# A change to a kernel

A Trainium2 kernel in raw Bass. Each change is traced through the code before it is run; then its result is given, and at the end why.

## The inputs

The reference program's inputs, by name, type and shape:

~~~text
x: float32 [3125, 256]
src: int32 [50000]
dst: int32 [50000]
edge_weight: float32 [50000]
L0_gnn_fc_w: float32 [3, 256, 256]
L0_gnn_fc_b: float32 [3, 256]
L0_gnn_ch_w: float32 [3, 4, 64, 64]
L0_gnn_ch_b: float32 [3, 4, 64]
L0_gnn_mlp_w: float32 [256, 768]
L0_gnn_mlp_b: float32 [256]
L0_ffn_gamma: float32 [256]
L0_ffn_beta: float32 [256]
L0_ffn_Wr: float32 [256, 8]
L0_ffn_br: float32 [8]
L0_ffn_W1: float32 [8, 256, 512]
L0_ffn_b1: float32 [8, 512]
L0_ffn_W2: float32 [8, 512, 256]
L0_ffn_b2: float32 [8, 256]
L1_gnn_Wp: float32 [256, 20]
L1_gnn_bp: float32 [20]
L1_gnn_gp: float32 [20]
L1_gnn_betap: float32 [20]
L1_gnn_Wk: float32 [400, 256]
L1_gnn_bk: float32 [256]
L1_gnn_gk: float32 [256]
L1_gnn_betak: float32 [256]
L1_gnn_We: float32 [512, 1]
L1_gnn_be: float32 [1]
L1_gnn_Wn: float32 [256, 256]
L1_gnn_bn: float32 [256]
L1_gnn_W_ih: float32 [768, 256]
L1_gnn_W_hh: float32 [768, 256]
L1_gnn_b_ih: float32 [768]
L1_gnn_b_hh: float32 [768]
L1_gnn_g_ln: float32 [256]
L1_gnn_beta_ln: float32 [256]
L1_gnn_Wc: float32 [512, 256]
L1_gnn_bc: float32 [256]
L1_gnn_gc: float32 [256]
L1_gnn_betac: float32 [256]
L1_ffn_attention_mask: float32 [8, 1, 1, 128]
L1_ffn_wr: float32 [256, 1]
L1_ffn_br: float32 [1]
L1_ffn_w1: float32 [256, 1024]
L1_ffn_b1: float32 [1024]
L1_ffn_w2: float32 [1024, 256]
L1_ffn_b2: float32 [256]
~~~

## The kernel

This version passes the check below. Parts that the changes do not touch are left out, as marked.

~~~python
from contextlib import ExitStack
import concourse.bass as bass
import numpy as np
from concourse import mybir
F32 = mybir.dt.float32
BF16 = mybir.dt.bfloat16
I32 = mybir.dt.int32
ALU = mybir.AluOpType
ACT = mybir.ActivationFunctionType
AX = mybir.AxisListType
P = 128
N, D, E = 3125, 256, 50000
KC = D // P
NT = -(-N // P)
NP = NT * P
ET = 392
EP = ET * P
IG = 4
NI = 416
IP = NI // IG
L = 3
C, DH = 4, 64
NE, H = 8, 512
KD = 20
ND = KD + 1
KCH = 111
NS = 32
G = 4
NG = NI // G
UG = 8
# ... lines 31 to 33 left out
UT = 4
# ... lines 35 to 48 left out
    def sb(self, name, shape, dt=F32):
        return self.stack.enter_context(self.nc.sbuf_tensor(f"{self.name}_{name}", shape, dt))
    def ps(self, name, shape=(P, 512)):
        return self.stack.enter_context(self.nc.psum_tensor(f"{self.name}_{name}", list(shape), F32))
    def sem(self, name):
        handle = self.nc.alloc_semaphore(f"{self.name}_{name}")
        USED.append(handle)
        return handle
    def block(self):
        return self.stack.enter_context(self.nc.Block())
def wait(eng, sem, value):
    if not (isinstance(value, int) and value <= 0):
        eng.wait_ge(sem, value)
class Steps:
    def __init__(self, eng, sem):
        self.eng, self.sem, self.n = eng, sem, 0
# ... lines 65 to 74 left out
        for body, lag in stages:
# ... lines 76 to 90 left out
def each(eng, body, count, unroll):
    pipeline(eng, [(body, 0)], count, unroll)
def at(i):
    return bass.ds(i, 1)
def tile_of(t, i, width=None):
    return t[:, at(i), 0:width or t.shape[2]].rearrange("p a d -> p (a d)")
def group(table, i):
    return table[:, bass.ds(i * G, G)]
def flat_places(nc, engine, table, first, n, largest):
    return nc.values_load_multi_w_load_instructions(
        table[:, bass.ds(first, n)], engines=(engine,), min_val=0, max_val=largest,
        skip_runtime_bounds_check_because="they are made from clamped tiles")[1]
def stat(mean_rstd, t, n):
    return mean_rstd[:, at(t), n:n + 1].rearrange("p a b -> p (a b)")
def bcast(vector, rows):
    return vector.rearrange("(a n) -> a n", a=1).to_broadcast((rows, vector.shape[0]))
def constants(nc, top):
    k = {}
    k["ident"] = top.sb("ident", [P, P])
    k["iota"] = top.sb("iota", [P, P])
    k["ones"] = top.sb("ones", [P, P])
    k["eps"] = top.sb("eps", [P, 1])
    with Phase(nc, "const") as ph:
        made, ready = ph.sem("made"), ph.sem("ready")
        block = ph.block()
# ... lines 116 to 143 left out
        none = ph.sb("none", [P, cols])
        place = ph.sb("place", [P, cols])
        place_i = ph.sb("place_i", [P, cols], I32)
        count = ph.sb("count", [P, NT])
        total = ph.sb("total", [P, NT])
        start = ph.sb("start", [P, NT])
        zero = ph.sb("zero", [P, NT])
        below = ph.sb("below", [P, P])
        slot = ph.sb("slot", [P, 1], I32)
# ... lines 153 to 158 left out
        loaded, own, pool_own = ph.sem("loaded"), ph.sem("own"), ph.sem("pool_own")
# ... lines 160 to 162 left out
        copied, stored, issued = ph.sem("copied"), ph.sem("stored"), ph.sem("issued")
        block = ph.block()
        rows = lambda a: a.rearrange("(p c) -> p c", p=P)
# ... lines 166 to 266 left out
def degrees_and_items(nc, t, k, edges, g, tile_row):
    with Phase(nc, "items") as ph:
        cols = EP // P
        B = 14
# ... lines 271 to 284 left out
        w = {n: ph.sb(n, [P, IG, NT]) for n in ("past", "hot", "pick")}
# ... lines 286 to 290 left out
        places = ph.sb("places", [1, NI])
# ... lines 292 to 294 left out
        s = {n: ph.sem(n) for n in ("loaded", "own", "hot", "used", "deg", "root", "cnt", "idx", "gathered", "recf",
                                    "turned", "table", "row_out", "row_in", "rooted", "const", "rowmade")}
        block = ph.block()
# ... lines 298 to 309 left out
            step = Steps(dve, s["own"])
# ... lines 311 to 356 left out
            step(dve.tensor_scalar(v["shift"][:, :], v["end"][:, :], -1.0, 0.0, ALU.add, ALU.max))
# ... lines 358 to 372 left out
            step(dve.tensor_tensor_scan(v["cum"][:, :], v["span"][:, :], v["zero"][:, :], 0.0, ALU.add, ALU.add))
            step.done()
            step(dve.tensor_tensor(v["shift"][:, :], v["span"][:, :], v["cum"][:, :], ALU.subtract))
            step.done()
            step(dve.tensor_tensor(v["shift"][:, :], v["shift"][:, :], v["firstf"][:, :], ALU.add))
            step.done()
            wide = (P, IG, NT)
            step(dve.tensor_tensor(w["past"][:, :, :], v["cum"][:, :].unsqueeze(1).to_broadcast(wide),
                                   it["idx"][:, :].unsqueeze(2).to_broadcast(wide), ALU.is_le))
# ... lines 382 to 384 left out
            step(dve.tensor_tensor(w["hot"][:, :, :], v["iota25"][:, :].unsqueeze(1).to_broadcast(wide),
                                   it["tile"][:, :].unsqueeze(2).to_broadcast(wide), ALU.is_equal))
# ... lines 387 to 389 left out
            step(dve.tensor_tensor(w["pick"][:, :, :], w["hot"][:, :, :],
                                   v["shift"][:, :].unsqueeze(1).to_broadcast(wide), ALU.mult))
# ... lines 392 to 429 left out
        def _(act):
            act.wait_ge(s["root"], 1)
            for n in names:
                act.activation(root[n][:, :], root[n][:, :], ACT.Sqrt).then_inc(s["rooted"], 1)
# ... lines 434 to 469 left out
def aggregate(nc, name, k, g, table, width, acc, weights, factors=None):
    S = 4
    with Phase(nc, name) as ph:
        col = ph.sb("col", [P, S, G], I32)
# ... lines 474 to 476 left out
        rows = ph.sb("rows", [P, S, G, width])
        hot = ph.sb("hot", [P, S, G, P])
        out = [ph.ps(f"out{u}") for u in range(2 * G)]
        col_ready, scalars, issued, hot_ready, summed, added, zeroed = (
            ph.sem(n) for n in ("col_ready", "scalars", "issued", "hot_ready", "summed", "added", "zeroed"))
        here = [ph.sem(f"here{u}") for u in range(S)]
        block = ph.block()
        largest = (NT - 1) * acc.shape[2]
        flat = acc[:, :, :].rearrange("p t d -> p (t d)")
# ... lines 486 to 516 left out
                    one_hot = dve.tensor_scalar(hot[:, u, j, :], k["iota"][:, :], dst[:, u, j:j + 1],
                                                wgt[:, u, j:j + 1], ALU.is_equal, ALU.mult)
# ... lines 519 to 546 left out
        stats = ph.sb("stats", [P, NT, 6])
        counted, taken, rooted, done = (ph.sem(n) for n in ("counted", "taken", "rooted", "done"))
        block = ph.block()
# ... lines 550 to 560 left out
        def _(act):
            act.wait_ge(taken, NT)
            act.activation(mean_rstd[:, :, 1], mean_rstd[:, :, 1], ACT.Sqrt, bias=k["eps"][:, 0:1]
                           ).then_inc(rooted, 1)
# ... lines 565 to 572 left out
        zeroed, loaded, diag_in, wide, made, read, bmade, bread = (
            ph.sem(n) for n in ("zeroed", "loaded", "diag_in", "wide", "made", "read", "bmade", "bread"))
        block = ph.block()
# ... lines 576 to 595 left out
        def _(pool):
            pool.memset(diag[:, :, :, :], 0.0).then_inc(zeroed, 1)
# ... lines 598 to 602 left out
                    dve.tensor_scalar(fcb_wide[:, l, c, :], k["ones"][:, :], fcb[:, l, c:c + 1], None, ALU.mult
                                      ).then_inc(wide, 1)
# ... lines 605 to 633 left out
        node = ph.sb("node", [P, UT, D])
        turned = ph.sb("turned", [P, UT, KC, P])
        feat = ph.sb("feat", [P, UT, D])
        row = ph.sb("row", [P, UT, D])
        turn_ps = [ph.ps(f"turn{u}") for u in range(UT)]
        out_ps = [ph.ps(f"out{u}") for u in range(UT)]
        scaled, ready, turn, copied, product, biased, rowed, added = (
            ph.sem(n) for n in ("scaled", "ready", "turn", "copied", "product", "biased", "rowed", "added"))
        stored = [ph.sem(f"stored{u}") for u in range(UT)]
        block = ph.block()
# ... lines 644 to 649 left out
                    dve.tensor_scalar(node[:, u, :], tile_of(x, t), stat(g["stats"], t, 0), stat(g["stats"], t, 1),
                                      ALU.subtract, ALU.mult).then_inc(ready, 1)
# ... lines 652 to 675 left out
            def front(t, b, u):
                if l > 0:
                    wait(act, scaled, t + 1)
                    wait(act, turn, t + 1 - UT)
                    act.activation(node[:, u, :], sums[:, u, :], ACT.Relu).then_inc(ready, 1)
# ... lines 681 to 715 left out
                def body(t, b, u):
                    wait(sp, rowed, t + 1)
                    sp.dma_start(table_t[at(t), :, :].rearrange("a p d -> (a p) d"), row[:, u, :]
                                 ).then_inc(stored[u], 16)
# ... lines 720 to 722 left out
def normalised_columns(nc, name, k, x, stats, xT, score, score_w, score_b, gamma=None, beta=None, add_back=False):
    n = score.shape[2]
    with Phase(nc, name) as ph:
        node = ph.sb("node", [P, UT, D])
        turned = ph.sb("turned", [P, UT, KC, P])
        w = ph.sb("w", [P, KC, n])
        b_wide = ph.sb("b_wide", [P, n])
        affine = ph.sb("affine", [P, 2, KC])
        turn_ps = [ph.ps(f"turn{u}") for u in range(UT)]
        score_ps = [ph.ps(f"score{u}") for u in range(UT)]
        loaded, ready, turn, copied, kept, scored, taken, summed = (
            ph.sem(s) for s in ("loaded", "ready", "turn", "copied", "kept", "scored", "taken", "summed"))
        loads = 2 if gamma is None else 4
        block = ph.block()
# ... lines 737 to 745 left out
        def _(dve):
            def front(t, b, u):
# ... lines 748 to 753 left out
            def back(t, b, u):
                dve.wait_ge(scored, t + 1)
                dve.tensor_tensor(tile_of(score, t), score_ps[u][:, 0:n], b_wide[:, :], ALU.add
                                  ).then_inc(taken, 1)
            dve.wait_ge(loaded, 16 * loads)
            pipeline(dve, [(front, 0), (back, 2)], NT, UT)
            dve.wait_ge(taken, NT)
            if add_back:
                dve.wait_ge(summed, NT)
        @block.scalar
        def _(act):
            act.wait_ge(loaded, 16 * loads)
            def body(t, b, u):
                act.wait_ge(turn, t + 1)
                wait(act, scored, t + 1 - UT)
                wait(act, kept, t + 1 - UT)
                if gamma is None:
                    act.activation(turned[:, u, :, :].rearrange("p c q -> p (c q)"), turn_ps[u][:, 0:D], ACT.Copy
                                   ).then_inc(copied, 1)
                else:
# ... lines 774 to 776 left out
                    ins.then_inc(copied, 1)
            each(act, body, NT, UT)
        @block.gpsimd
        def _(pool):
            def body(t, b, u):
                wait(pool, copied, t + 1)
                pool.tensor_copy(xT[:, :, bass.ds(t * P, P)], turned[:, u, :, :]).then_inc(kept, 1)
            each(pool, body, NT, UT)
            pool.wait_ge(kept, NT)
        @block.tensor
        def _(pe):
            pe.wait_ge(loaded, 16 * loads)
            def front(t, b, u):
                pe.wait_ge(ready, t + 1)
                wait(pe, copied, t + 1 - UT)
                for c in range(KC):
                    tr = pe.transpose(turn_ps[u][:, c * P:(c + 1) * P], node[:, u, c * P:(c + 1) * P],
                                      k["ident"][:, :])
                tr.then_inc(turn, 1)
            def back(t, b, u):
                pe.wait_ge(copied, t + 1)
                wait(pe, taken, t + 1 - UT)
                for c in range(KC):
                    mm = pe.matmul(score_ps[u][:, 0:n], turned[:, u, c, :], w[:, c, :],
                                   start=(c == 0), stop=(c == KC - 1))
                mm.then_inc(scored, 1)
            pipeline(pe, [(front, 0), (back, 1)], NT, UT)
def apply_norm(nc, name, src, stats, out):
    with Phase(nc, name) as ph:
        done = ph.sem("done")
        block = ph.block()
        @block.vector
        def _(dve):
            def body(t, b, u):
                dve.tensor_scalar(tile_of(out, t), tile_of(src, t), stat(stats, t, 0), stat(stats, t, 1),
# ... lines 812 to 820 stand in the diff
        rest = ph.sb("rest", wide)
# ... lines 822 to 865 stand in the diff
        junk = ph.sb("junk", [P, NP])
        before = ph.sb("before", [P, P])
        parts = ph.sb("parts", [P, NT, 4])
        rank = ph.sb("rank", [P, NT])
        out, here, made, zeroed, counted, own = (
            ph.sem(n) for n in ("out", "here", "made", "zeroed", "counted", "own"))
        block = ph.block()
        @block.sync
        def _(sp):
            with nc.allow_non_contiguous_dma(reason="3200 words, once"):
                sp.dma_start(row_dram.rearrange("(t p) -> p t", p=P), weight[:, :, 0]).then_inc(out, 16)
            sp.wait_ge(out, 16)
            sp.dma_start(wide[:, :], bcast(row_dram, P)).then_inc(here, 16)
        @block.gpsimd
        def _(pool):
            pool.affine_select(out=before[:, :], in_=k["ones"][:, :], compare_op=ALU.is_ge, fill=0.0,
                               base=-1, pattern=[[-1, P]], channel_multiplier=1).then_inc(made, 1)
        @block.vector
        def _(dve):
            step = Steps(dve, own)
            dve.memset(parts[:, :, :], 0.0).then_inc(zeroed, 1)
            dve.wait_ge(zeroed, 1)
            dve.wait_ge(here, 16)
            dve.wait_ge(made, 1)
# ... lines 890 to 907 left out
def experts(nc, name, k, xT, x, coef, coef_of, w1, b1, w2, b2, count, gelu):
    FIFTH = 5
    TU = NT // FIFTH
    HALF = TU * P // 2
    HM = H // P
    UNITS = 2 * FIFTH
    with Phase(nc, name) as ph:
        w1_s = ph.sb("w1", [P, 2, KC, H])
        w2_s = ph.sb("w2", [P, 2, HM, D])
        b1_s = ph.sb("b1", [P, 2, HM])
        b2_s = ph.sb("b2", [P, 2, D])
        hidden = ph.sb("hidden", [P, 2, HM, TU * P])
        h_ps = [ph.ps(f"h{j}") for j in range(4)]
        y_ps = [ph.ps(f"y{j}") for j in range(4)]
        product, active, y_done, y_added, biased = (
            ph.sem(n) for n in ("product", "active", "y_done", "y_added", "biased"))
        here = [ph.sem(f"here{j}") for j in range(2)]
        block = ph.block()
# ... lines 926 to 936 left out
        def _(pe):
            def up(i, b, u):
                es, c = divmod(u, FIFTH)
                pe.wait_ge(here[es], (b + 1) * 64)
                for n in range(2 * HM):
                    m, half = divmod(n, 2)
                    wait(pe, active, i * 2 * HM + (n + 1 - 4))
                    for kc in range(KC):
                        mm = pe.matmul(h_ps[n % 4][:, 0:HALF], w1_s[:, es, kc, m * P:(m + 1) * P],
# ... lines 946 to 988 left out
PRE = D + KD + 2
# ... lines 990 to 994 left out
        node = ph.sb("node", [P, UT, D])
        turned = ph.sb("turned", [P, UT, KC, P])
        row = ph.sb("row", [P, UT, T3])
        turn_ps = [ph.ps(f"turn{u}") for u in range(UT)]
        out_ps = [ph.ps(f"out{u}") for u in range(UT)]
        zeroed, set_, loaded, ready, turn, copied, product, biased, taken = (
            ph.sem(n) for n in ("zeroed", "set", "loaded", "ready", "turn", "copied", "product", "biased", "taken"))
# ... lines 1002 to 1006 left out
        def _(pool):
            pool.memset(b_wide[:, :], 0.0).then_inc(zeroed, 1)
            pool.memset(row[:, :, D:T3], 1.0).then_inc(set_, 1)
            pool.wait_ge(set_, 1)
# ... lines 1011 to 1024 left out
            def body(i, b, u):
                wait(sp, biased, i + 1)
                sp.dma_start(table_t[at(i), :, :].rearrange("a p d -> (a p) d"), row[:, u, :]
                             ).then_inc(stored[u], 16)
# ... lines 1029 to 1033 left out
            def front(i, b, u):
                wait(dve, turn, i + 1 - UT)
                dve.tensor_scalar(node[:, u, :], tile_of(x, i), stat(stats, i, 0), stat(stats, i, 1),
                                  ALU.subtract, ALU.mult).then_inc(ready, 1)
# ... lines 1038 to 1047 left out
        def _(act):
            def body(i, b, u):
                act.wait_ge(turn, i + 1)
                wait(act, product, i + 1 - UT)
                act.activation(turned[:, u, :, :].rearrange("p c q -> p (c q)"), turn_ps[u][:, 0:D], ACT.Copy
                               ).then_inc(copied, 1)
            each(act, body, NT, UT)
# ... lines 1055 to 1094 left out
        def _(act):
            act.wait_ge(ready, 1)
            act.activation(var[:, :], var[:, :], ACT.Sqrt, bias=k["eps"][:, 0:1], scale=1.0 / KD).then_inc(rooted, 1)
# ... lines 1098 to 1100 left out
            def run(instruction):
                step(instruction)
                step.done()
# ... lines 1104 to 1124 left out
def kronecker_items(nc, k, t, g, narrow, narrow_table, kron_sum, below_max, item_max):
    with Phase(nc, "kron") as ph:
# ... lines 1127 to 1162 left out
        W = ND + 1
        @block.sync
        def _(sp):
            sp.dma_start(gain[:, :], bcast(t["gk"], P)).then_inc(s["loaded"], 16)
            sp.dma_start(shift[:, :], bcast(t["betak"], P)).then_inc(s["loaded"], 16)
            sp.dma_start(wk[:, :, :], t["Wk"].rearrange("(c p) n -> p c n", c=4)).then_inc(s["loaded"], 16)
# ... lines 1169 to 1202 left out
                def body(i, b, u):
                    act.wait_ge(s["kronT"], i * G + j + 1)
                    act.activation(kronT[:, j, :, :].rearrange("p c q -> p (c q)"), kronT_ps[0:KCH, :], ACT.Copy
                                   ).then_inc(s["kronT_read"], 1)
                return body
            def root(h):
                def body(i, b, u):
                    act.wait_ge(s["taken"], 2 * i + h + 1)
                    act.activation(std[:, h, :], mv[:, h, :, 1:2].rearrange("p a b -> p (a b)"), ACT.Sqrt,
                                   bias=k["eps"][:, 0:1]).then_inc(s["rooted"], 1)
# ... lines 1213 to 1384 left out
        def _(sp):
            sp.dma_start(tiles_i[:, :], bcast(tile_row, P)).then_inc(loaded, 16)
# ... lines 1387 to 1437 left out
        def _(sp):
            for w, name in ((w_ih, "W_ihT"), (w_hh, "W_hhT")):
                sp.dma_start(w[:, :, :], t[name].rearrange("(c p) n -> p c n", p=P)).then_inc(s["loaded"], 16)
            for w, name in ((b_ih, "b_ih"), (b_hh, "b_hh")):
                sp.dma_start(w[:, :], bcast(t[name], P)).then_inc(s["loaded"], 16)
# ... lines 1443 to 1531 left out
def combine(nc, k, t, state, stats, kron_sum, out):
    with Phase(nc, "comb") as ph:
# ... lines 1534 to 1544 left out
        def _(sp):
            sp.dma_start(w[:, :, :], t["Wc"].rearrange("(c p) n -> p c n", p=P)).then_inc(s["loaded"], 16)
            for b, name in ((bias, "bc"), (gain, "g_ln"), (shift, "beta_ln")):
                sp.dma_start(b[:, :], bcast(t[name], P)).then_inc(s["loaded"], 16)
# ... lines 1549 to 1560 left out
            def back(i, b, u):
                dve.wait_ge(s["product"], i + 1)
                dve.tensor_tensor(tile_of(out, i, D), out_ps[u][:, 0:D], bias[:, :], ALU.add).then_inc(s["done"], 1)
# ... lines 1564 to 1566 left out
        def _(pool):
            def body(i, b, u):
                wait(pool, s["turn"], i + 1 - UT)
                pool.tensor_copy(both[:, u, 1, :], tile_of(kron_sum, i)).then_inc(s["second"], 1)
            each(pool, body, NT, UT)
        @block.scalar
        def _(act):
            def body(i, b, u):
                act.wait_ge(s["turn"], i + 1)
                wait(act, s["product"], i + 1 - UT)
                act.activation(turned[:, u, :, :].rearrange("p c q -> p (c q)"), turn_ps[u][:, :], ACT.Copy
                               ).then_inc(s["copied"], 1)
            each(act, body, NT, UT)
        @block.tensor
        def _(pe):
            pe.wait_ge(s["loaded"], 64)
            def front(i, b, u):
# ... lines 1584 to 1586 left out
                for c in range(2 * KC):
                    tr = pe.transpose(turn_ps[u][:, c * P:(c + 1) * P],
                                      both[:, u, c // KC, (c % KC) * P:(c % KC + 1) * P], k["ident"][:, :])
                tr.then_inc(s["turn"], 1)
            def back(i, b, u):
                pe.wait_ge(s["copied"], i + 1)
                wait(pe, s["done"], i + 1 - UT)
                for c in range(2 * KC):
                    mm = pe.matmul(out_ps[u][:, 0:D], turned[:, u, c, :], w[:, c, :],
# ... lines 1596 to 1598 left out
def add_normalised(nc, t, y, stats, x):
    with Phase(nc, "fin") as ph:
        gain = ph.sb("gain", [P, D])
        shift = ph.sb("shift", [P, D])
        tmp = ph.sb("tmp", [P, UT, D])
        loaded, steps, positive, done = (ph.sem(n) for n in ("loaded", "steps", "positive", "done"))
        block = ph.block()
        @block.sync
        def _(sp):
            sp.dma_start(gain[:, :], bcast(t["gc"], P)).then_inc(loaded, 16)
            sp.dma_start(shift[:, :], bcast(t["betac"], P)).then_inc(loaded, 16)
        @block.vector
        def _(dve):
            dve.wait_ge(loaded, 32)
            def front(i, b, u):
                h = tmp[:, u, :]
                wait(dve, done, i + 1 - UT)
                dve.tensor_scalar(h, tile_of(y, i, D), stat(stats, i, 0), stat(stats, i, 1),
                                  ALU.subtract, ALU.mult).then_inc(steps, 1)
                dve.wait_ge(steps, 3 * i + 1)
                dve.tensor_tensor(h, h, gain[:, :], ALU.mult).then_inc(steps, 1)
                dve.wait_ge(steps, 3 * i + 2)
                dve.tensor_tensor(h, h, shift[:, :], ALU.add).then_inc(steps, 1)
            def back(i, b, u):
                dve.wait_ge(positive, i + 1)
                dve.tensor_tensor(tile_of(x, i), tmp[:, u, :], tile_of(x, i), ALU.add).then_inc(done, 1)
# ... lines 1625 to 1627 left out
        def _(act):
            def body(i, b, u):
                act.wait_ge(steps, 3 * (i + 1))
                act.activation(tmp[:, u, :], tmp[:, u, :], ACT.Relu).then_inc(positive, 1)
            each(act, body, NT, UT)
def load_nodes(nc, t, x):
    with Phase(nc, "load") as ph:
        here = ph.sem("here")
        block = ph.block()
        @block.sync
        def _(sp):
            sp.dma_start(x[:, :, :], t["x"].rearrange("(t p) d -> p t d", p=P)).then_inc(here, 16)
            sp.wait_ge(here, 16)
def store_nodes(nc, x, out):
    with Phase(nc, "store") as ph:
        stored = ph.sem("stored")
# ... lines 1644 to 1646 left out
        def _(sp):
            sp.dma_start(out[0:whole * P, :].rearrange("(t p) d -> p t d", p=P), x[:, 0:whole, :]
                         ).then_inc(stored, 16)
            sp.dma_start(out[whole * P:N, :], x[0:N - whole * P, whole, :]).then_inc(stored, 16)
            sp.wait_ge(stored, 32)
def program(nc, t, out, stop=9):
    USED.clear()
    edges = {n: nc.dram_tensor(f"edges_{n}", (EP,), I32 if n != "weight" else F32, kind="Internal").ap()
             for n in ("src", "dst", "weight")}
    tile_row = nc.dram_tensor("tile_row", (NI,), I32, kind="Internal").ap()
# ... lines 1657 to 1662 stand in the diff
        x = top.sb("x", [P, NT, D])
        acc = top.sb("acc", [P, NT, D])
        g = {n: top.sb(n, [P, NI]) for n in ("item_dst", "item_w")}
        g["item_src"] = top.sb("item_src", [P, NI], I32)
        g["item_at"] = {n: top.sb(f"item_at{n}", [1, NI], I32) for n in (D, T3, NS)}
        g["norm_in"] = top.sb("norm_in", [P, NT])
        g["norm_out"] = top.sb("norm_out", [P, NT])
        g["stats"] = top.sb("stats", [P, NT, 2])
        load_nodes(nc, t, x)
        order_edges(nc, t, k, edges)
        degrees_and_items(nc, t, k, edges, g, tile_row)
        with Phase(nc, "gnn0") as ph:
            mix = ph.sb("mix", [P, L + 1, KC, 2 * D])
            bias = ph.sb("bias", [P, L, D])
            channel_bias = ph.sb("channel_bias", [P, L, D])
            mlp_bias = ph.sb("mlp_bias", [P, D])
            first_gnn_weights(nc, t, k, mix, bias, channel_bias, mlp_bias)
            layer_stats(nc, "st0", k, x, g["stats"])
            for l in range(L + 1):
                first_gnn_nodes(nc, l, k, g, x, acc, mix, bias, channel_bias, mlp_bias, table)
                if l < L:
# ... lines 1684 to 1706 stand in the diff
                kron_sum = ph.sb("kron_sum", [P, NT, D])
                edge_w = ph.sb("edge_w", [P, NI])
                factor = ph.sb("factor", [P, NI])
                layer_stats(nc, "st3", k, x, g["stats"])
                with Phase(nc, "items1") as at_items:
                    pre = at_items.sb("pre", [P, NT, PRE - D])
                    narrow = at_items.sb("narrow", [P, NT, NS])
                    below_max = at_items.sb("below_max", [P, NI])
                    item_max = at_items.sb("item_max", [P, NI])
                    second_gnn_nodes(nc, k, t, x, g["stats"], pre, wide_table)
# ... lines 1717 to 1721 left out
                gated_update(nc, k, t, x, g["stats"], att, acc)
                layer_stats(nc, "st4", k, acc, g["stats"])
                combine(nc, k, t, acc, g["stats"], kron_sum, att)
                layer_stats(nc, "st5", k, att, g["stats"])
                add_normalised(nc, t, att, g["stats"], x)
        clear_semaphores(nc)
        if stop >= 4:
            with Phase(nc, "ffn1") as ph:
                xT = ph.sb("xT", [P, KC, NP])
                weight = ph.sb("weight", [P, NT, 1])
                coef = ph.sb("coef", [P, 1, NT])
# ... lines 1733 to 1741 left out
def padded_kronecker(weight, bias):
    rows = np.zeros((4 * KCH, D), np.float32)
# ... lines 1744 to 1778 left out
~~~

## The check

Each version is built for the chip and then run in the instruction-level simulator with its race detector on. The run must end, and the outputs must be finite and agree with the reference within bounds. A version can fail by a data race, a semaphore race, a deadlock, NaN or inf, wrong values, a read of memory that it has not written, or a refusal by the build. The simulator fills memory that was never written with NaN and refuses most reads of bytes that still belong to an earlier tile.

## Change 1, to the kernel above

~~~diff
--- before.py
+++ after.py
@@ -812,9 +812,101 @@
                                   ALU.subtract, ALU.mult).then_inc(done, 1)
             each(dve, body, NT, UT)
             dve.wait_ge(done, NT)
-def route_two(nc, k, logits, coef):
+ST = 2 * NT + NE - 1
+HM = H // P
+def expert_rows(nc, k, t, x, stats, logits, w):
+    with Phase(nc, "rows") as ph:
+        node = ph.sb("node", [P, UT, D])
+        scaled = ph.sb("scaled", [P, UT, D])
+        row = ph.sb("row", [P, UT, D])
+        turned = ph.sb("turned", [P, UT, KC, P])
+        wr = ph.sb("wr", [P, KC, NE])
+        br = ph.sb("br", [P, NE])
+        affine = ph.sb("affine", [P, 2, D])
+        zeros = ph.sb("zeros", [P, D])
+        turn_ps = [ph.ps(f"turn{u}") for u in range(UT)]
+        score_ps = [ph.ps(f"score{u}") for u in range(UT)]
+        loaded, zeroed, ready, gained, rowed, turn, copied, kept, scored, taken = (
+            ph.sem(s) for s in ("loaded", "zeroed", "ready", "gained", "rowed", "turn", "copied", "kept", "scored",
+                                "taken"))
+        block = ph.block()
+        @block.sync
+        def _(sp):
+            with nc.allow_non_contiguous_dma(reason="few words, once"):
+                sp.dma_start(wr[:, :, :], t["Wr"].rearrange("(c p) n -> p c n", p=P)).then_inc(loaded, 16)
+                sp.dma_start(br[:, :], bcast(t["br"], P)).then_inc(loaded, 16)
+            sp.dma_start(affine[:, 0, :], bcast(t["gamma"], P)).then_inc(loaded, 16)
+            sp.dma_start(affine[:, 1, :], bcast(t["beta"], P)).then_inc(loaded, 16)
+            sp.wait_ge(zeroed, 1)
+            sp.dma_start(w["slot_rows"].rearrange("(s p) d -> p s d", p=P),
+                         zeros[:, :].unsqueeze(1).to_broadcast((P, ST, D))).then_inc(w["cleared"], 16)
+            for e in range(NE):
+                sp.dma_start(w["w1"][:, e, :, :], t["W1"][e].rearrange("(c p) n -> p c n", p=P)
+                             ).then_inc(w["here"], 16)
+                sp.dma_start(w["w2"][:, e, :, :], t["W2"][e].rearrange("(m p) n -> p m n", p=P)
+                             ).then_inc(w["here"], 16)
+            sp.dma_start(w["b1"][:, :], bcast(t["b1"].rearrange("e n -> (e n)"), P)).then_inc(w["here"], 16)
+            sp.dma_start(w["b2"][:, :], bcast(t["b2"].rearrange("e n -> (e n)"), P)).then_inc(w["here"], 16)
+            sp.wait_ge(w["cleared"], 16)
+        @block.vector
+        def _(dve):
+            dve.memset(zeros[:, :], 0.0).then_inc(zeroed, 1)
+            def front(i, b, u):
+                wait(dve, gained, i + 1 - UT)
+                dve.tensor_scalar(node[:, u, :], tile_of(x, i), stat(stats, i, 0), stat(stats, i, 1),
+                                  ALU.subtract, ALU.mult).then_inc(ready, 1)
+            def mid(i, b, u):
+                dve.wait_ge(gained, i + 1)
+                wait(dve, turn, i + 1 - UT)
+                wait(dve, kept, i + 1 - UT)
+                dve.tensor_tensor(row[:, u, :], scaled[:, u, :], affine[:, 1, :], ALU.add).then_inc(rowed, 1)
+            def back(i, b, u):
+                dve.wait_ge(scored, i + 1)
+                dve.tensor_tensor(tile_of(logits, i), score_ps[u][:, 0:NE], br[:, :], ALU.add).then_inc(taken, 1)
+            dve.wait_ge(loaded, 64)
+            pipeline(dve, [(back, 3), (front, 0), (mid, 1)], NT, UT)
+            dve.wait_ge(taken, NT)
+        @block.gpsimd
+        def _(pool):
+            pool.wait_ge(loaded, 64)
+            def body(i, b, u):
+                pool.wait_ge(ready, i + 1)
+                wait(pool, rowed, i + 1 - UT)
+                pool.tensor_tensor(scaled[:, u, :], node[:, u, :], affine[:, 0, :], ALU.mult).then_inc(gained, 1)
+            each(pool, body, NT, UT)
+        @block.scalar
+        def _(act):
+            def keep(i, b, u):
+                act.wait_ge(rowed, i + 1)
+                act.activation(tile_of(x, i), row[:, u, :], ACT.Copy).then_inc(kept, 1)
+            def body(i, b, u):
+                act.wait_ge(turn, i + 1)
+                wait(act, scored, i + 1 - UT)
+                act.activation(turned[:, u, :, :].rearrange("p c q -> p (c q)"), turn_ps[u][:, 0:D], ACT.Copy
+                               ).then_inc(copied, 1)
+            pipeline(act, [(body, 1), (keep, 0)], NT, UT)
+            act.wait_ge(kept, NT)
+        @block.tensor
+        def _(pe):
+            pe.wait_ge(loaded, 64)
+            def front(i, b, u):
+                pe.wait_ge(rowed, i + 1)
+                wait(pe, copied, i + 1 - UT)
+                for c in range(KC):
+                    tr = pe.transpose(turn_ps[u][:, c * P:(c + 1) * P], row[:, u, c * P:(c + 1) * P],
+                                      k["ident"][:, :])
+                tr.then_inc(turn, 1)
+            def back(i, b, u):
+                pe.wait_ge(copied, i + 1)
+                wait(pe, taken, i + 1 - UT)
+                for c in range(KC):
+                    mm = pe.matmul(score_ps[u][:, 0:NE], turned[:, u, c, :], wr[:, c, :],
+                                   start=(c == 0), stop=(c == KC - 1))
+                mm.then_inc(scored, 1)
+            pipeline(pe, [(front, 0), (back, 1)], NT, UT)
+def route_two(nc, k, logits, share, slot, places):
     with Phase(nc, "route") as ph:
-        wide = [P, NT, NE]
+        wide, turned = [P, NT, NE], [P, NE, NT]
         left = ph.sb("left", wide)
         best = ph.sb("best", wide)
         hot = [ph.sb(f"hot{j}", wide) for j in range(2)]
@@ -822,44 +914,263 @@
         top = [ph.sb(f"top{j}", [P, NT]) for j in range(2)]
         pick = ph.sb("pick", [P, NT])
         ex = ph.sb("ex", [P, NT])
-        share = [ph.sb(f"share{j}", [P, NT]) for j in range(2)]
-        own, made, diff, exped = ph.sem("own"), ph.sem("made"), ph.sem("diff"), ph.sem("exped")
-        block = ph.block()
-        spread = lambda a: a[:, :].unsqueeze(2).to_broadcast(tuple(wide))
+        both = ph.sb("both", turned)
+        zero = ph.sb("zero", turned)
+        totals = ph.sb("totals", turned)
+        begun = ph.sb("begun", turned)
+        spot = ph.sb("spot", turned)
+        e8 = {n: ph.sb(n, [P, NE]) for n in ("count", "ceil", "tiles", "cum", "cumcount", "shift")}
+        e8_i = ph.sb("e8_i", [P, NE], I32)
+        tile_iota = ph.sb("tile_iota", [P, ST])
+        past = ph.sb("past", [P, ST, NE])
+        expert = ph.sb("expert", [P, ST])
+        offsets = ph.sb("offsets", [P, ST, 3])
+        below = ph.sb("below", [P, P])
+        total_ps = ph.ps("total_ps")
+        within_ps = ph.ps("within_ps")
+        own, made, diff, exped, pairs, summed = (
+            ph.sem(n) for n in ("own", "made", "diff", "exped", "pairs", "summed"))
+        block = ph.block()
+        spread = lambda a: a.unsqueeze(2).to_broadcast(tuple(wide))
+        flat = lambda a: a[:, :, :].rearrange("p e t -> p (e t)")
         @block.gpsimd
         def _(pool):
             pool.iota(left[:, :, :], pattern=[[0, NT], [-1, NE]], base=NE, channel_multiplier=0,
                       allow_small_or_imprecise_dtypes=True).then_inc(made, 1)
+            pool.iota(tile_iota[:, :], pattern=[[1, ST]], base=0, channel_multiplier=0,
+                      allow_small_or_imprecise_dtypes=True).then_inc(made, 1)
+            pool.affine_select(out=below[:, :], in_=k["ones"][:, :], compare_op=ALU.is_ge, fill=0.0,
+                               base=-1, pattern=[[1, P]], channel_multiplier=-1).then_inc(made, 1)
+        @block.tensor
+        def _(pe):
+            pe.wait_ge(made, 3)
+            pe.wait_ge(pairs, 1)
+            pe.matmul(total_ps[:, 0:NE * NT], k["ones"][:, :], flat(both), start=True, stop=True
+                      ).then_inc(summed, 1)
+            pe.matmul(within_ps[:, 0:NE * NT], below[:, :], flat(both), start=True, stop=True
+                      ).then_inc(summed, 1)
         @block.vector
         def _(dve):
             step = Steps(dve, own)
             def run(instruction):
                 step(instruction)
                 step.done()
-            dve.wait_ge(made, 1)
+            dve.wait_ge(made, 3)
             for j, given in enumerate((logits, rest)):
                 run(dve.tensor_reduce(top[j][:, :], given[:, :, :], AX.X, ALU.max))
-                run(dve.tensor_tensor(best[:, :, :], given[:, :, :], spread(top[j]), ALU.is_equal))
+                run(dve.tensor_tensor(best[:, :, :], given[:, :, :], spread(top[j][:, :]), ALU.is_equal))
                 run(dve.tensor_tensor(best[:, :, :], best[:, :, :], left[:, :, :], ALU.mult))
                 run(dve.tensor_reduce(pick[:, :], best[:, :, :], AX.X, ALU.max))
-                run(dve.tensor_tensor(hot[j][:, :, :], best[:, :, :], spread(pick), ALU.is_equal))
+                run(dve.tensor_tensor(hot[j][:, :, :], best[:, :, :], spread(pick[:, :]), ALU.is_equal))
                 if j == 0:
                     run(dve.scalar_tensor_tensor(out=rest[:, :, :], in0=hot[0][:, :, :], scalar=-3.0e38,
                                                  in1=logits[:, :, :], op0=ALU.mult, op1=ALU.add))
+            run(dve.tensor_tensor(both[:, :, :].rearrange("p e t -> p t e"), hot[0][:, :, :], hot[1][:, :, :],
+                                  ALU.add))
+            dve.sem_inc(pairs, 1)
             run(dve.tensor_tensor(pick[:, :], top[1][:, :], top[0][:, :], ALU.subtract))
             dve.sem_inc(diff, 1)
+            run(dve.memset(zero[:, :, :], 0.0))
+            dve.wait_ge(summed, 2)
+            run(dve.tensor_copy(flat(totals), total_ps[:, 0:NE * NT]))
+            run(dve.tensor_tensor_scan(flat(begun), flat(totals), flat(zero), 0.0, ALU.add, ALU.add))
+            run(dve.tensor_tensor(flat(spot), flat(begun), flat(totals), ALU.subtract))
+            run(dve.tensor_tensor(flat(spot), flat(spot), within_ps[:, 0:NE * NT], ALU.add))
+            run(dve.tensor_reduce(e8["count"][:, :], totals[:, :, :], AX.X, ALU.add))
+            run(dve.tensor_scalar(e8["ceil"][:, :], e8["count"][:, :], float(P - 1), None, ALU.add))
+            run(dve.tensor_copy(e8_i[:, :], e8["ceil"][:, :]))
+            run(dve.tensor_scalar(e8_i[:, :], e8_i[:, :], 7, None, ALU.arith_shift_right))
+            run(dve.tensor_copy(e8["tiles"][:, :], e8_i[:, :]))
+            none = zero[:, :, 0:1].rearrange("p e a -> p (e a)")
+            run(dve.tensor_tensor_scan(e8["cum"][:, :], e8["tiles"][:, :], none, 0.0, ALU.add, ALU.add))
+            run(dve.tensor_tensor_scan(e8["cumcount"][:, :], e8["count"][:, :], none, 0.0, ALU.add, ALU.add))
+            run(dve.tensor_tensor(e8["shift"][:, :], e8["cum"][:, :], e8["tiles"][:, :], ALU.subtract))
+            run(dve.scalar_tensor_tensor(out=e8["shift"][:, :], in0=e8["shift"][:, :], scalar=float(P),
+                                         in1=e8["cumcount"][:, :], op0=ALU.mult, op1=ALU.subtract))
+            run(dve.tensor_tensor(e8["shift"][:, :], e8["shift"][:, :], e8["count"][:, :], ALU.add))
+            run(dve.tensor_tensor(spot[:, :, :], spot[:, :, :],
+                                  e8["shift"][:, :].unsqueeze(2).to_broadcast(tuple(turned)), ALU.add))
+            for j in range(2):
+                run(dve.tensor_tensor(best[:, :, :], hot[j][:, :, :], spot[:, :, :].rearrange("p e t -> p t e"),
+                                      ALU.mult))
+                run(dve.tensor_reduce(pick[:, :], best[:, :, :], AX.X, ALU.add))
+                run(dve.tensor_copy(slot[:, :, j:j + 1].rearrange("p t a -> p (t a)"), pick[:, :]))
+            many = (P, ST, NE)
+            run(dve.tensor_tensor(past[:, :, :], e8["cum"][:, :].unsqueeze(1).to_broadcast(many),
+                                  tile_iota[:, :].unsqueeze(2).to_broadcast(many), ALU.is_le))
+            run(dve.tensor_reduce(expert[:, :], past[:, :, :], AX.X, ALU.add))
+            for j, size in enumerate((KC * H, H, D)):
+                run(dve.tensor_scalar(offsets[:, :, j:j + 1].rearrange("p s a -> p (s a)"), expert[:, :],
+                                      float(NE - 1), float(size), ALU.min, ALU.mult))
+            run(dve.tensor_copy(places[:, :], offsets[0:1, :, :].rearrange("p s a -> p (s a)")))
             dve.wait_ge(exped, 1)
+            shares = [share[:, :, j:j + 1].rearrange("p t a -> p (t a)") for j in range(2)]
             run(dve.tensor_scalar(pick[:, :], ex[:, :], 1.0, None, ALU.add))
-            run(dve.reciprocal(share[0][:, :], pick[:, :]))
-            run(dve.tensor_tensor(share[1][:, :], ex[:, :], share[0][:, :], ALU.mult))
-            for j in range(2):
-                run(dve.tensor_tensor(hot[j][:, :, :], hot[j][:, :, :], spread(share[j]), ALU.mult))
-            run(dve.tensor_tensor(coef[:, :, :].rearrange("p e t -> p t e"), hot[0][:, :, :], hot[1][:, :, :],
-                                  ALU.add))
+            run(dve.reciprocal(shares[0], pick[:, :]))
+            run(dve.tensor_tensor(shares[1], ex[:, :], shares[0], ALU.mult))
         @block.scalar
         def _(act):
             act.wait_ge(diff, 1)
             act.activation(ex[:, :], pick[:, :], ACT.Exp).then_inc(exped, 1)
+            act.wait_ge(exped, 1)
+def scatter_rows(nc, xn, slot, slot_rows):
+    with Phase(nc, "scatter") as ph:
+        row = ph.sb("row", [P, UT, D])
+        col = ph.sb("col", [P, UT, 2], I32)
+        ready, issued = ph.sem("ready"), ph.sem("issued")
+        sent = [ph.sem(f"sent{u}") for u in range(UT)]
+        block = ph.block()
+        @block.scalar
+        def _(act):
+            def body(i, b, u):
+                wait(act, sent[u], b * 32)
+                act.activation(col[:, u, :], slot[:, at(i), :].rearrange("p a j -> p (a j)"), ACT.Copy)
+                act.activation(row[:, u, :], tile_of(xn, i), ACT.Copy).then_inc(ready, 1)
+            each(act, body, NT, UT)
+        @block.gpsimd
+        def _(pool):
+            def body(i, b, u):
+                wait(pool, ready, i + 1)
+                pool.sem_inc(issued, 1)
+                for j in range(2):
+                    pool.indirect_dma_start(
+                        out=slot_rows, out_offset=bass.IndirectOffsetOnAxis(ap=col[:, u, j:j + 1], axis=0),
+                        in_=row[:, u, :], in_offset=None).then_inc(sent[u], 16)
+            each(pool, body, NT, UT)
+            for u in range(UT):
+                pool.wait_ge(sent[u], 32 * ((NT - 1 - u) // UT + 1))
+def routed_experts(nc, k, w, places, y_rows):
+    S = 4
+    with Phase(nc, "moe") as ph:
+        row = ph.sb("row", [P, S, D])
+        rowT = ph.sb("rowT", [P, 2, KC, P])
+        biased = ph.sb("biased", [P, 2, H])
+        hidden = ph.sb("hidden", [P, 2, H])
+        hiddenT = ph.sb("hiddenT", [P, 2, HM, P])
+        y = ph.sb("y", [P, S, D])
+        rowT_ps, h_ps, hiddenT_ps, y_ps = ([ph.ps(f"{n}{j}") for j in range(2)]
+                                           for n in ("rowT_ps", "h_ps", "hiddenT_ps", "y_ps"))
+        s = {n: ph.sem(n) for n in ("turned", "copied", "up", "biased", "active", "hturned", "hcopied", "down",
+                                    "done")}
+        here = [ph.sem(f"here{u}") for u in range(S)]
+        stored = [ph.sem(f"stored{u}") for u in range(S)]
+        block = ph.block()
+        slots = w["slot_rows"].rearrange("(s p) d -> s p d", p=P)
+        outs = y_rows.rearrange("(s p) d -> s p d", p=P)
+        w1 = w["w1"][:, :, :, :].rearrange("p e c n -> p (e c n)")
+        w2 = w["w2"][:, :, :, :].rearrange("p e m n -> p (e m n)")
+        LARGEST = (NE - 1) * KC * H
+        @block.sync
+        def _(sp):
+            def load(i, b, u):
+                wait(sp, s["turned"], i + 1 - S)
+                sp.dma_start(row[:, u, :], slots[at(i), :, :].rearrange("a p d -> (a p) d")).then_inc(here[u], 16)
+            def store(i, b, u):
+                sp.wait_ge(s["done"], i + 1)
+                sp.dma_start(outs[at(i), :, :].rearrange("a p d -> (a p) d"), y[:, u, :]).then_inc(stored[u], 16)
+            pipeline(sp, [(load, 0), (store, 5)], ST, S)
+            for u in range(S):
+                sp.wait_ge(stored[u], 16 * ((ST - 1 - u) // S + 1))
+        @block.tensor
+        def _(pe):
+            def turn_row(i, b, u):
+                pe.wait_ge(here[u], (b + 1) * 16)
+                wait(pe, s["copied"], i - 1)
+                for c in range(KC):
+                    tr = pe.transpose(rowT_ps[u % 2][:, c * P:(c + 1) * P], row[:, u, c * P:(c + 1) * P],
+                                      k["ident"][:, :])
+                tr.then_inc(s["turned"], 1)
+            def up(i, b, u):
+                at_w = flat_places(nc, mybir.EngineType.PE, places, i * 3, 1, LARGEST)[0]
+                pe.wait_ge(s["copied"], i + 1)
+                wait(pe, s["biased"], i - 1)
+                for c in range(KC):
+                    mm = pe.matmul(h_ps[u % 2][:, :], rowT[:, u % 2, c, :], w1[:, bass.ds(at_w + c * H, H)],
+                                   start=(c == 0), stop=(c == KC - 1))
+                mm.then_inc(s["up"], 1)
+            def turn_hidden(i, b, u):
+                pe.wait_ge(s["active"], i + 1)
+                wait(pe, s["hcopied"], i - 1)
+                for m in range(HM):
+                    tr = pe.transpose(hiddenT_ps[u % 2][:, m * P:(m + 1) * P], hidden[:, u % 2, m * P:(m + 1) * P],
+                                      k["ident"][:, :])
+                tr.then_inc(s["hturned"], 1)
+            def down(i, b, u):
+                at_w = flat_places(nc, mybir.EngineType.PE, places, i * 3, 1, LARGEST)[0]
+                pe.wait_ge(s["hcopied"], i + 1)
+                wait(pe, s["done"], i - 1)
+                for m in range(HM):
+                    mm = pe.matmul(y_ps[u % 2][:, 0:D], hiddenT[:, u % 2, m, :], w2[:, bass.ds(at_w + m * D, D)],
+                                   start=(m == 0), stop=(m == HM - 1))
+                mm.then_inc(s["down"], 1)
+            pe.wait_ge(w["here"], 16 * (2 * NE + 2))
+            pipeline(pe, [(up, 1), (down, 3), (turn_row, 0), (turn_hidden, 2)], ST, S)
+        @block.scalar
+        def _(act):
+            def activate(i, b, u):
+                act.wait_ge(s["biased"], i + 1)
+                wait(act, s["hturned"], i - 1)
+                act.activation(hidden[:, u % 2, :], biased[:, u % 2, :], ACT.Gelu).then_inc(s["active"], 1)
+            def copy_row(i, b, u):
+                act.wait_ge(s["turned"], i + 1)
+                act.activation(rowT[:, u % 2, :, :].rearrange("p c q -> p (c q)"), rowT_ps[u % 2][:, 0:D],
+                               ACT.Copy).then_inc(s["copied"], 1)
+            def copy_hidden(i, b, u):
+                act.wait_ge(s["hturned"], i + 1)
+                act.activation(hiddenT[:, u % 2, :, :].rearrange("p m q -> p (m q)"), hiddenT_ps[u % 2][:, :],
+                               ACT.Copy).then_inc(s["hcopied"], 1)
+            pipeline(act, [(activate, 1), (copy_row, 0), (copy_hidden, 2)], ST, S)
+        @block.vector
+        def _(dve):
+            def bias(i, b, u):
+                at_b = flat_places(nc, mybir.EngineType.DVE, places, i * 3 + 1, 1, (NE - 1) * H)[0]
+                dve.wait_ge(s["up"], i + 1)
+                wait(dve, s["active"], i - 1)
+                dve.tensor_tensor(biased[:, u % 2, :], h_ps[u % 2][:, :], w["b1"][:, bass.ds(at_b, H)], ALU.add
+                                  ).then_inc(s["biased"], 1)
+            def finish(i, b, u):
+                at_b = flat_places(nc, mybir.EngineType.DVE, places, i * 3 + 2, 1, (NE - 1) * D)[0]
+                dve.wait_ge(s["down"], i + 1)
+                wait(dve, stored[u], b * 16)
+                dve.tensor_tensor(y[:, u, :], y_ps[u % 2][:, 0:D], w["b2"][:, bass.ds(at_b, D)], ALU.add
+                                  ).then_inc(s["done"], 1)
+            dve.wait_ge(w["here"], 16 * (2 * NE + 2))
+            pipeline(dve, [(bias, 1), (finish, 3)], ST, S)
+def gather_experts(nc, x, share, slot, y_rows):
+    with Phase(nc, "back") as ph:
+        col = ph.sb("col", [P, UT, 2], I32)
+        got = ph.sb("got", [P, UT, 2, D])
+        ready, issued, added = ph.sem("ready"), ph.sem("issued"), ph.sem("added")
+        here = [ph.sem(f"here{u}") for u in range(UT)]
+        block = ph.block()
+        @block.scalar
+        def _(act):
+            def body(i, b, u):
+                wait(act, here[u], b * 32)
+                act.activation(col[:, u, :], slot[:, at(i), :].rearrange("p a j -> p (a j)"), ACT.Copy
+                               ).then_inc(ready, 1)
+            each(act, body, NT, UT)
+        @block.gpsimd
+        def _(pool):
+            def body(i, b, u):
+                wait(pool, ready, i + 1)
+                wait(pool, added, 2 * (i + 1 - UT))
+                pool.sem_inc(issued, 1)
+                for j in range(2):
+                    pool.indirect_dma_start(
+                        out=got[:, u, j, :], out_offset=None, in_=y_rows,
+                        in_offset=bass.IndirectOffsetOnAxis(ap=col[:, u, j:j + 1], axis=0)).then_inc(here[u], 16)
+            each(pool, body, NT, UT)
+        @block.vector
+        def _(dve):
+            def body(i, b, u):
+                wait(dve, here[u], (b + 1) * 32)
+                for j in range(2):
+                    wait(dve, added, 2 * i + j)
+                    dve.scalar_tensor_tensor(out=tile_of(x, i), in0=got[:, u, j, :], scalar=stat(share, i, j),
+                                             in1=tile_of(x, i), op0=ALU.mult, op1=ALU.add).then_inc(added, 1)
+            each(dve, body, NT, UT)
+            dve.wait_ge(added, 2 * NT)
 def choose_half(nc, k, row_dram, weight, coef, chosen):
     with Phase(nc, "rank") as ph:
         wide = ph.sb("wide", [P, NP])
@@ -1657,6 +1968,8 @@
     table = nc.dram_tensor("table", (NP, D), F32, kind="Internal").ap()
     wide_table = nc.dram_tensor("wide_table", (NP, T3), F32, kind="Internal").ap()
     narrow_table = nc.dram_tensor("narrow_table", (NP, T2), F32, kind="Internal").ap()
+    slot_rows, y_rows = (nc.dram_tensor(n, (ST * P, D), F32, kind="Internal").ap()
+                         for n in ("slot_rows", "y_rows"))
     weight_row = nc.dram_tensor("weight_row", (NP,), F32, kind="Internal").ap()
     with Phase(nc, "all") as top:
         k = constants(nc, top)
@@ -1684,23 +1997,22 @@
                     aggregate(nc, f"agg{l}", k, g, table, D, acc, g["item_w"])
         clear_semaphores(nc)
         if stop >= 2:
-            with Phase(nc, "moe") as ph:
-                xT = ph.sb("xT", [P, KC, NP])
+            with Phase(nc, "ffn0") as ph:
                 logits = ph.sb("logits", [P, NT, NE])
-                coef = ph.sb("coef", [P, NE, NT])
+                share = ph.sb("share", [P, NT, 2])
+                slot = ph.sb("slot", [P, NT, 2], I32)
+                places = ph.sb("places", [1, ST * 3], I32)
+                w = {"w1": ph.sb("w1", [P, NE, KC, H]), "w2": ph.sb("w2", [P, NE, HM, D]),
+                     "b1": ph.sb("b1", [P, NE * H]), "b2": ph.sb("b2", [P, NE * D]),
+                     "here": ph.sem("here"), "cleared": ph.sem("cleared"), "slot_rows": slot_rows}
                 layer_stats(nc, "st1", k, x, g["stats"])
                 apply_norm(nc, "an1", x, g["stats"], acc)
                 layer_stats(nc, "st2", k, acc, g["stats"])
-                normalised_columns(nc, "nc1", k, acc, g["stats"], xT, logits, t["Wr"], t["br"],
-                                   t["gamma"], t["beta"])
-                route_two(nc, k, logits, coef)
-                experts(nc, "moe", k, xT, x, coef,
-                        lambda e, n: coef[:, at(e), n:n + 1].rearrange("p a b -> p (a b)"),
-                        lambda e: t["W1"][at(e)].rearrange("a (c p) n -> p (a c) n", p=P),
-                        lambda e: t["b1"][at(e)].rearrange("a (m p) -> p (a m)", p=P),
-                        lambda e: t["W2"][at(e)].rearrange("a (m p) n -> p (a m) n", p=P),
-                        lambda e: t["b2"][at(e)].to_broadcast((P, D)),
-                        NE, ACT.Gelu)
+                expert_rows(nc, k, t, acc, g["stats"], logits, w)
+                route_two(nc, k, logits, share, slot, places)
+                scatter_rows(nc, acc, slot, slot_rows)
+                routed_experts(nc, k, w, places, y_rows)
+                gather_experts(nc, x, share, slot, y_rows)
         clear_semaphores(nc)
         if stop >= 3:
             with Phase(nc, "gnn1") as ph:
~~~

### Trace

**Step 1. The hunks.**
- Hunk 1 adds `ST` = 57 and `HM` = 4.
- `expert_rows` is new: 8 PSUM banks, 10 semaphores, weight loads on `w["here"]`, zeroing of `slot_rows` on `w["cleared"]`.
- `route_two` drops `coef` and gains `both`, `totals`, `begun`, `spot`, `e8`, `past`, `offsets`, two PSUM tiles, and semaphores `pairs` and `summed`. It writes `share`, `slot` and `places`.
- `scatter_rows`, `routed_experts` (8 banks) and `gather_experts` are new.
- `program` adds DRAM `slot_rows` and `y_rows` of 7296 rows, and the phase "ffn0" that owns the weights.

**Step 2. Space and counts.** Weights take 32768 + 32768 + 16384 + 8192 = 90112 B per partition. `x` and `acc` take 51200 B and the item tables about 10 KB. The largest inner phase, `routed_experts`, takes about 22.5 KB. The sum is near 177 KB against about 208 KB, so it fits. Tiles needed: 6400 pairs with at most 127 pad rows for each of 8 experts give at most floor(7416/128) = 57, which is `ST`.

**Step 3. `expert_rows`, vector and pool.** Is a slot of `node`, `scaled` or `row` reused early? At i = 4, `front` waits `gained` ≥ 1, so pool has read `node[0]`. Pool waits `rowed` ≥ 1 before rewriting `scaled[0]`. `mid` waits `turn` ≥ 1 and `kept` ≥ 1 before rewriting `row[0]`. At i = 24 the values are 21 throughout. `keep` overwrites `acc` tile i after `rowed` i+1, which follows `gained`, `ready` and thus the read in `front(i)`. No gap here.

**Step 4. `expert_rows`, PE and ACT.** `turn_ps[u]` is rewritten after `copied` i-3, `turned` after `scored` i-3, `score_ps` after `taken` i-3. Could the stage order lock? DVE at tick T begins with `back(T-3)`, which needs `scored` T-2. PE issues that in tick T-2, after a `front(T-2)` that needs `rowed` T-1, given by DVE in tick T-1. ACT `body(T-3)` needs only `turn` T-2. The chain moves.

**Step 5. Cross-phase DMAs.** `w["here"]` receives 2·8 + 2 = 18 increments of 16 = 288. PE and DVE both wait `16 * (2 * NE + 2)` = 288, the full total, so no partial count can satisfy them. `zeros` lives in the inner phase, but `sp.wait_ge(w["cleared"], 16)` holds that phase until its reader has landed.

**Step 6. `route_two`, arithmetic.** `below[p, j]` is kept where j - p - 1 ≥ 0, so `within_ps` counts rows p < j. `spot` is the exclusive scan plus that count, then gains 128·(exclusive tiles) - (exclusive count). Each pair gets a unique row. `expert` counts `cum` ≤ s and is clamped to 7; offsets of 1024, 512 and 256 match the flattened weights. PE waits `pairs`, raised after `run` has waited for `both`. The values are right.

**Step 7. `route_two`, `pick`.** The old text went straight from `dve.sem_inc(diff, 1)` to `dve.wait_ge(exped, 1)`. Now many instructions lie between. Who touches `pick` in that span? Its lines that matter here, in order:
- `run(dve.tensor_tensor(pick[:, :], top[1][:, :], top[0][:, :], ALU.subtract))`, then `dve.sem_inc(diff, 1)`.
- ACT: `act.wait_ge(diff, 1)`, then `act.activation(ex[:, :], pick[:, :], ACT.Exp).then_inc(exped, 1)`, which reads all 25 columns.
- DVE, in the j = 0 trip of the slot loop: `run(dve.tensor_reduce(pick[:, :], best[:, :, :], AX.X, ALU.add))`, which writes the same 25 columns.
- Only after that loop, `past` and `offsets` comes `dve.wait_ge(exped, 1)`.

Does another wait order the read before that write? `dve.wait_ge(summed, 2)` is met by the two matmuls. PE waits `made` and `pairs`, and neither comes from ACT; `pairs` is even raised before `diff`. All `step.done()` waits are on `own`, which only DVE increments. No path leads from the completion of the Exp to the `tensor_reduce`. The Trainium skill's overview says that engines run in parallel and meet only through semaphores, so ACT's read and DVE's write are unordered. About twenty DVE instructions lie between, so the Exp normally finishes first and the values may come out right, but that is timing and not an order. The j = 1 trip writes `pick` again, equally unordered.

**Step 8. Other reuse in `route_two`.** Is `best` or `hot` shared with another engine? Only DVE touches them. `both` is read by PE and never rewritten. The PSUM tiles are read after `summed` 2. `ex` is read after `exped`. The final write of `pick`, `ex + 1.0`, follows `exped`. `pick` in the slot loop is the only gap.

**Step 9. `scatter_rows`.** ACT waits `sent[u]` ≥ 32b before rewriting `col` and `row`. The `col` copy carries no increment; `ready` sits on the next ACT instruction, and the skill calls ACT's queue strict FIFO. Whether the detector takes that as completion order is not printed. Final waits are 32·7 for u = 0 and 32·6 for the others, matching 25 tiles. Overlapping scatters go to distinct rows.

**Step 10. `routed_experts`.** `copy_row(i)` rewrites `rowT[i % 2]` with no direct wait on `up(i-2)`. ACT has by then passed `activate(i-1)`, which waited `biased` ≥ i, which DVE raised after `up` ≥ i, so the read is done. `copy_hidden(i)` follows `activate(i+1)`, hence `bias(i+1)`, which DVE issued after `finish(i-2)` had waited for `down(i-2)`. `h_ps`, `hiddenT_ps` and `y_ps` are guarded at i-1. `y[u]` waits `stored[u]` ≥ 16b. At tick T, `up(T-1)` needs only `copy_row(T-1)` from ACT tick T-1, and `store` at lag 5 needs `done` T-4. This section is ordered on the printed lines; the body of `pipeline` is left out.

**Step 11. `gather_experts`.** Pool waits `added` ≥ 2(i-3), which covers both reads of `got[u]` at i-4. DVE waits `here[u]` ≥ 32(b+1), and the two adds into `x` are chained through `added`. It holds.

**Step 12. Weighing.** The certain fault is the one in Step 7: ACT's Exp reads `pick` while DVE may rewrite it, with `exped` awaited too late. It holds on every schedule as a missing order, and a race detector should report it. The unseen points (the `col` copy, the lag of 5) are only possibilities, and their phases run after `route_two`. The forecast is a data race on `pick`.

Verdict before the run: it fails with a data race (chance of passing: 6 in 100).

### Result

The version failed with a data race.

~~~text
RaceCondition: Single-core race (core 0)
WRITE(route_pick) without proper synchronization with prior op READ(route_pick) which is Activation instruction #1242, but this WRITE is only synchronized with Activation instructions through #1241.
Prior Instruction I-6849 : ACT Activation wait:S[route_diff]>=1 out=[dt.float32@route_ex_set:[[25, 128], [1, 25]]] in=[dt.float32@route_pick_set:[[25, 128], [1, 25]], 0, 1, 0] func=ActivationFunctionType.Exp  update:S[route_exped]++1
Current Instruction I-6817 : DVE TensorReduce wait:S[route_own]>=30 out=[dt.float32@route_pick_set:[[25, 128], [1, 25]]] in=[dt.float32@route_best_set:[[200, 128], [8, 25], [1, 8]]] op=AluOpType.add axis=AxisListType.X  update:S[route_own]++1
~~~

## Trying a fix

Step 7 found this fault: the prior READ is ACT's Exp #1242 of `route_pick`, and the WRITE is DVE's add reduction after `route_own` 30, synchronized only through Activation #1241. The repair moves the `exped` wait ahead of the slot loop.

~~~diff
--- before.py
+++ after.py
@@ -991,4 +991,5 @@
             run(dve.tensor_tensor(spot[:, :, :], spot[:, :, :],
                                   e8["shift"][:, :].unsqueeze(2).to_broadcast(tuple(turned)), ALU.add))
+            dve.wait_ge(exped, 1)
             for j in range(2):
                 run(dve.tensor_tensor(best[:, :, :], hot[j][:, :, :], spot[:, :, :].rearrange("p e t -> p t e"),
@@ -1004,5 +1005,4 @@
                                       float(NE - 1), float(size), ALU.min, ALU.mult))
             run(dve.tensor_copy(places[:, :], offsets[0:1, :, :].rearrange("p s a -> p (s a)")))
-            dve.wait_ge(exped, 1)
             shares = [share[:, :, j:j + 1].rearrange("p t a -> p (t a)") for j in range(2)]
             run(dve.tensor_scalar(pick[:, :], ex[:, :], 1.0, None, ALU.add))
~~~

With the wait moved, both `pick` reductions follow the completed Exp, and the later reads of `ex` remain covered. ACT needs only `diff`, raised earlier, so no circular wait arises; counts and space stay the same. The remaining risk is a second fault in the scatter, expert or gather phases, which run after this one, with `pipeline` not printed. Passing is the likelier outcome. Chance of passing: 80 in 100.

The patched version passed the check.

The run confirms that the earlier wait removes the reported race, and the later phases passed; the patched version was not run on a chip. The patch cures the fault, keeping the whole change. It gives up the overlap of the Exp with the slot loop, whose multiplies and the work on `past` and `offsets` do not need `exped`. Giving the slot loop a scratch tile of its own in place of `pick` would also remove this pair of accesses.

## Why change 1 failed

The rule that decides is in the Trainium skill's overview: engines run in parallel and are ordered only by semaphores. Before the change, `dve.wait_ge(exped, 1)` stood directly after `dve.sem_inc(diff, 1)`, so no write of `pick` could come between. A chip has the same hazard: a late Exp would read slot numbers and give wrong shares. How often is not known.

The trace in hindsight. Step 7 decided it and named the exact pair.

Step 10 has a false statement. "`copy_hidden(i)` follows `activate(i+1)`" fails at i = 56, because `ST` is 57 and there is no `activate(57)`. There `act.wait_ge(s["hturned"], i + 1)` protects `hiddenT`: PE issues `turn_hidden(56)` after `down(54)`, and PE completes in program order.

Two sentences omit a wait. Step 10's "`up(T-1)` needs only `copy_row(T-1)` from ACT tick T-1" leaves out `wait(pe, s["biased"], i - 1)`, which DVE meets in an earlier tick. Step 4's "ACT `body(T-3)` needs only `turn` T-2" leaves out `wait(act, scored, i + 1 - UT)`, also met by an earlier tick.

Steps 4 and 10 rest on the left-out body of `pipeline`. The patched version keeps the `col` copy without its own increment and the store lag of 5, so the check accepts both doubts of Steps 9 and 12.

To carry over. When work is inserted between a semaphore signal to another engine and the wait for its answer, check each inserted write against the buffers which that engine may still be reading or writing, and each inserted read against those which it may still be writing, scratch tiles reused under one name first.
